# A change to a kernel

A Trainium2 kernel in raw Bass. Each change is traced through the code before it is run; then its result is given, and at the end why.

## The inputs

From the reference program:

~~~python
kernel_name = 'mk_seq_preln_d1_jaxref_r8_727b3c'
_drawn_inputs = setup_inputs
def setup_inputs(seed: int=0):
    np.random.seed(seed)
    _w = jnp.asarray
    def _L0_attn_setup():
        import jax, jax.numpy as jnp
        import numpy as np
        EMBED_DIM = 128
        NUM_HEADS = 16
        HEAD_DIM = EMBED_DIM // NUM_HEADS
        FEATURE_EPS = 1e-06
        DEN_EPS = 1e-06
        key = jax.random.key(seed)
        k_x, k_qw, k_qb, k_ow, k_ob = jax.random.split(key, 5)
        b, l = (2, 256)
        x = jax.random.normal(k_x, (b, l, EMBED_DIM), dtype=jnp.float32)
        s = 1.0 / np.sqrt(EMBED_DIM)
        qkv_w = jax.random.uniform(k_qw, (3 * EMBED_DIM, EMBED_DIM), minval=-s, maxval=s, dtype=jnp.float32)
        qkv_b = jax.random.uniform(k_qb, (3 * EMBED_DIM,), minval=-s, maxval=s, dtype=jnp.float32)
        out_w = jax.random.uniform(k_ow, (EMBED_DIM, EMBED_DIM), minval=-s, maxval=s, dtype=jnp.float32)
        out_b = jax.random.uniform(k_ob, (EMBED_DIM,), minval=-s, maxval=s, dtype=jnp.float32)
        return {'x': x, 'qkv_w': qkv_w, 'qkv_b': qkv_b, 'out_w': out_w, 'out_b': out_b}
    _L0_attn_in = _L0_attn_setup()
    def _L0_ffn_setup():
        import jax, jax.numpy as jnp
        import numpy as np
        B, S, D, E, K = (4, 256, 128, 8, 2)
        H = 4 * D
        key = jax.random.key(seed)
        k0, k1, k2, k3 = jax.random.split(key, 4)
        x = jax.random.normal(k0, (B, S, D), dtype=jnp.float32)
        router_w = jax.random.normal(k1, (E, D), dtype=jnp.float32) * 0.02
        w1 = jax.random.normal(k2, (E, H, D), dtype=jnp.float32) * 0.02
        w2 = jax.random.normal(k3, (E, D, H), dtype=jnp.float32) * 0.02
        return {'x': x, 'router_w': router_w, 'w1': w1, 'w2': w2}
    _L0_ffn_in = _L0_ffn_setup()
    _d = {'L0_attn_x': _L0_attn_in['x'], 'L0_attn_qkv_w': _L0_attn_in['qkv_w'], 'L0_attn_qkv_b': _L0_attn_in['qkv_b'], 'L0_attn_out_w': _L0_attn_in['out_w'], 'L0_attn_out_b': _L0_attn_in['out_b'], 'L0_ffn_router_w': _L0_ffn_in['router_w'], 'L0_ffn_w1': _L0_ffn_in['w1'], 'L0_ffn_w2': _L0_ffn_in['w2']}
    _x0 = _d['L0_attn_x']
    _d['L0_attn_x'] = jax.random.normal(jax.random.fold_in(jax.random.key(seed), 1), (4, 512, 128), dtype=_x0.dtype)
    del _x0
    return _d
def setup_inputs(seed=0):
    import zlib
    import numpy as np
    out = dict(_drawn_inputs(seed))
    spreads = {}
    factors = {'L0_ffn_router_w': 5.241, 'L0_ffn_w1': 4.622, 'L0_ffn_w2': 4.574}
    for name, (base, spread) in spreads.items():
        noise = np.random.default_rng([zlib.crc32(name.encode()), seed]).standard_normal(out[name].shape)
        drawn = base * np.exp(spread * noise) if base else spread * noise
        out[name] = jnp.asarray(drawn.astype(out[name].dtype))
    for name, factor in factors.items():
        out[name] = (out[name] * factor).astype(out[name].dtype)
    return out
~~~

## The kernel

This version passes the check below. Parts that the changes do not touch are left out, as marked.

~~~python
from contextlib import ExitStack
import numpy as np
import concourse.bass as bass
from concourse import mybir
P = 128
F32 = mybir.dt.float32
F32R = mybir.dt.float32r
BF16 = mybir.dt.bfloat16
I32 = mybir.dt.int32
ALU = mybir.AluOpType
ACT = mybir.ActivationFunctionType
AX = mybir.AxisListType
B, L, D = 4, 512, 128
HEADS, HD = 16, 8
E, H, TOPK = 8, 512, 2
T = B * L
TB = L // P
NT = T // P
HC = H // P
# ... lines 20 to 25 stand in the diff
KVS, CUMS, PRODS = 4, 3, 3
RING = 6
def constants():
    i = np.arange(P)
    tok = (np.arange(NT)[None, :, None] * P + i[:, None, None] + T * np.arange(TOPK)[None, None, :])
# ... lines 31 to 44 left out
def block_kernel(nc, x, qkv_wT, qkv_bT, out_wT, out_b, router_wT, w1T, w2T, const, out):
    with ExitStack() as ctx:
        def sb(name, shape, dt=F32):
            return ctx.enter_context(nc.sbuf_tensor(name, shape, dt))
        def sem(name):
            return ctx.enter_context(nc.semaphore(name))
        ps = ctx.enter_context(nc.psum_tensor("ps", [P, 8, 512], F32))
# ... lines 52 to 57 stand in the diff
            cs[name] = cst[:, at:at + width]
            at += width
        x_tok = sb("x_tok", [P, NT, D])
        x2 = sb("x2", [P, NT, D])
        rows = sb("rows", [P, NT, TOPK, ROW])
# ... lines 63 to 67 left out
        w1 = sb("w1", [P, E * H])
# ... lines 69 to 72 left out
        earlier = sb("earlier", [P, P], BF16)
        ones = sb("ones", [P, P], BF16)
# ... lines 75 to 87 left out
        kv = sb("kv", [P, KVS, L])
        cum = sb("cum", [P, CUMS, L])
        prod = sb("prod", [P, PRODS, L])
        den = sb("den", [P, P])
        rden = sb("rden", [P, P])
# ... lines 93 to 101 stand in the diff
        sel = sb("sel", [P, TB, TOPK, E])
        below = sb("below", [P, TB, E + TOPK])
        expd = sb("expd", [P, TB, E + TOPK])
# ... lines 105 to 115 stand in the diff
        tiles_at = sb("tiles_at", [P, E])
        pad_row = sb("pad_row", [P, E], I32)
        ahead = sb("ahead", [P, E, TILES])
# ... lines 119 to 124 stand in the diff
        padding = sb("padding", [P, ROW])
        xs = [sb(f"xs{i}", [P, ROW]) for i in range(RING)]
        dest = [sb(f"dest{i}", [P, 1], I32) for i in range(RING)]
        ys = [sb(f"ys{i}", [P, D]) for i in range(RING)]
        xsT = [sb(f"xsT{i}", [P, P]) for i in range(2)]
        w1e = [sb(f"w1e{i}", [P, H]) for i in range(2)]
# ... lines 131 to 137 left out
        s_x = [sem(f"s_xload{b}") for b in range(B)]
        s_wa, s_cst, s_w1, s_w2 = sem("s_wa"), sem("s_cst"), sem("s_w1"), sem("s_w2")
        s_set_dve, s_set_pool = sem("s_set_dve"), sem("s_set_pool")
        s_st1, s_mv1, s_rs1, s_xn1 = sem("s_st1"), sem("s_mv1"), sem("s_rs1"), sem("s_xn1")
        s_xTp, s_xT, s_qp, s_kp, s_vp = sem("s_xTp"), sem("s_xT"), sem("s_qp"), sem("s_kp"), sem("s_vp")
        s_q, s_k, s_vh, s_vl = sem("s_q"), sem("s_k"), sem("s_vh"), sem("s_vl")
        s_repp, s_rep, s_kv_p, s_kv_d, s_cum = sem("s_repp"), sem("s_rep"), sem("s_kv_p"), sem("s_kv_d"), sem("s_cum")
        s_keps, s_prod, s_sum = sem("s_keps"), sem("s_prod"), sem("s_sum")
        s_den, s_rden, s_rdp, s_rdr = sem("s_den"), sem("s_rden"), sem("s_rdp"), sem("s_rdr")
        s_att, s_yp, s_xb, s_x2 = sem("s_att"), sem("s_yp"), sem("s_xb"), sem("s_x2")
# ... lines 148 to 154 stand in the diff
        s_hidp, s_hid, s_resp, s_res, s_dest = sem("s_hidp"), sem("s_hid"), sem("s_resp"), sem("s_res"), sem("s_dest")
# ... lines 156 to 162 stand in the diff
        def later(b, s, n):
            b, s = divmod(STEPS * b + s + n, STEPS)
            return (b, s) if b < B else None
        def pool_makes(step):
# ... lines 167 to 172 stand in the diff
        @block.sync
        def _(sp):
            sp.dma_start(x_tok[:, 0:TB, :], x_v[0]).then_inc(s_x[0], 16)
            sp.dma_start(cst[:], const).then_inc(s_cst, 16)
            for dst, src in ((w_qkv, qkv_wT), (b_qkv, qkv_bT), (w_out, out_wT), (b_out, out_b), (w_rt, router_wT)):
                sp.dma_start(dst[:], src).then_inc(s_wa, 16)
            for b in range(1, B):
# ... lines 180 to 201 stand in the diff
                load(j, j % RING, j // RING)
            for t in range(RING):
                sp.wait_ge(s_ys[t], 16 * len(range(t, TILES, RING)))
            for b in range(B):
                sp.dma_start(yk[:, 0, TB * b:TB * b + TB, :], results_v[b][:, 0]).then_inc(s_back[b], 16)
                sp.dma_start(yk[:, 1, TB * b:TB * b + TB, :], results_v[b][:, 1]).then_inc(s_back[b], 16)
            for b in range(B):
                sp.wait_ge(s_fin, b + 1)
                sp.dma_start(out_v[b], x2[:, TB * b:TB * b + TB, :]).then_inc(s_out, 16)
            sp.wait_ge(s_out, 16 * B)
        @block.gpsimd
        def _(pool):
# ... lines 214 to 232 left out
            def key_value(b, s):
# ... lines 234 to 238 left out
                pool.tensor_tensor(kv[:, g % KVS], kT[:, b % 2], vrep[:, kvs_before(b, s, True) % 2],
                                   ALU.mult).then_inc(s_kv_p, 1)
            def back(b):
                if b > 0:
                    pool.wait_ge(s_xn2, TB * b)
                layernorm_scale(1, b, s_mv2, s_rs2)
            def sort(b, i):
                if i == 0:
                    pool.wait_ge(s_rt, ROUTE * (b + 1))
                    pool.wait_ge(s_xn2, TB * (b + 1))
                    pool.wait_ge(s_set_dve, 4)
                t, k = TB * b + i // TOPK, i % TOPK
# ... lines 251 to 262 stand in the diff
                if s in POOL_KVS:
                    key_value(0, s)
            for b in range(B):
                for s in range(STEPS):
                    if pool_makes(later(b, s, 3)):
                        key_value(*later(b, s, 3))
                    if s == 1 and b + 1 < B:
                        front(b + 1)
                    if s == 3 and b >= 1:
# ... lines 272 to 283 stand in the diff
                pool.wait_ge(s_dest, j + 1)
                pool.wait_ge(s_res, j + 1)
                pool.reg_add(last_row, zero, TOPK * T - 1)
                pool.indirect_dma_start(
# ... lines 288 to 296 stand in the diff
                send(j, j % RING, j // RING)
            for b in range(B):
                pool.wait_ge(s_back[b], 32)
                here = slice(TB * b, TB * b + TB)
                pool.tensor_tensor(yk[:, 0, here, :], yk[:, 0, here, :], yk[:, 1, here, :], ALU.add).then_inc(s_add, 1)
        @block.scalar
        def _(act):
# ... lines 304 to 311 left out
            def front_xT(b):
                act.wait_ge(s_xTp, b + 1)
                if b > 0:
                    act.wait_ge(s_vp, b)
                act.copy(xnT[:], ps[:, XK_B]).then_inc(s_xT, 1)
            def front_qkv(b):
# ... lines 318 to 326 left out
                act.activation(v_hi[:, b % 2], ps[:, QV_B], ACT.Identity, bias=b_qkv[:, 2:3]).then_inc(s_vh, 1)
            def replicated(b, s):
# ... lines 329 to 333 left out
                act.copy(vrep[:, here % 2], ps[:, REP_B + g % REPS]).then_inc(s_rep, 1)
            def rden_out(b):
                act.wait_ge(s_rdp, b + 1)
# ... lines 337 to 346 stand in the diff
            def back_x2T(b):
                act.wait_ge(s_x2Tp, b + 1)
                if b > 0:
                    act.wait_ge(s_lgp, b)
                act.copy(xn2T[:], ps[:, BACK_B]).then_inc(s_x2T, 1)
# ... lines 352 to 359 stand in the diff
            front_norm(0)
            front_xT(0)
# ... lines 362 to 365 left out
            for b in range(B):
                for s in range(STEPS):
                    if pool_makes(later(b, s, 3)):
# ... lines 369 to 378 stand in the diff
                        back_x2T(b - 1)
                    if s == 5 and b >= 1:
                        back_logits(b - 1)
                    if s == 5:
# ... lines 383 to 392 stand in the diff
                    act.wait_ge(s_hidp, j - 1)
                act.copy(xsT[t % 2][:], ps[:, ROWS_B + t % 2, 0:P]).then_inc(s_rowsT, 1)
            def hidden(j, t):
                act.wait_ge(s_hidp, j + 1)
                if not isinstance(j, int) or j >= 2:
                    act.wait_ge(s_resp, j - 1)
# ... lines 399 to 408 stand in the diff
            for j in range((TILES - 3) // 2 * 2, TILES):
                hidden(j, j)
                if j + 2 < TILES:
                    rows_out(j + 2, j)
        @block.tensor
        def _(pe):
            def front_transpose(b):
# ... lines 416 to 420 left out
                for t in range(TB):
                    mm = pe.transpose(ps[:, XK_B, P * t:P * t + P], xn[:, t], cs["ident"])
# ... lines 423 to 449 left out
            def sum_dims(b, s):
                n = STEPS * b + s
                pe.wait_ge(s_prod, n + 1)
                if s == 0:
                    if b > 0:
                        pe.wait_ge(s_rdr, b)
                    for t in range(TB):
                        mm = pe.matmul(ps[32 * t:32 * t + 32, DEN_B, 0:P], cs["head"],
# ... lines 458 to 466 left out
            def replicate_rden(b):
                pe.wait_ge(s_rden, b + 1)
                pe.wait_ge(s_set_dve, 3)
                for t in range(TB):
                    mm = pe.matmul(ps[:, DEN_B, P * t:P * t + P], spread_den[:, t].rearrange("p h e -> p (h e)"),
                                   rden[:], start=True, stop=True)
                mm.then_inc(s_rdp, 1)
# ... lines 474 to 480 stand in the diff
                mm.then_inc(s_yp, 1)
            def back_transpose(b):
                pe.wait_ge(s_x2, b + 1)
                pe.wait_ge(s_xn2, TB * (b + 1))
                for t in range(TB):
                    mm = pe.transpose(ps[:, BACK_B, P * t:P * t + P], rows[:, TB * b + t, 0, 0:D], cs["ident"])
                mm.then_inc(s_x2Tp, 1)
            def back_logits(b):
                pe.wait_ge(s_x2T, b + 1)
                for t in range(TB):
                    mm = pe.matmul(ps[:, BACK_B, E * t:E * t + E], xn2T[:, P * t:P * t + P], w_rt[:],
# ... lines 492 to 512 stand in the diff
                replicate(0, s)
            for b in range(B):
                for s in range(STEPS):
                    ahead_step = later(b, s, 4)
                    if ahead_step is not None and ahead_step[1] > 0:
# ... lines 518 to 524 left out
                    if s == 3 and b >= 1:
                        back_transpose(b - 1)
                    if s == 4:
# ... lines 528 to 549 stand in the diff
                if not isinstance(j, int) or j >= 2:
                    pe.wait_ge(s_hid, j - 1)
                for c in range(HC):
                    mm = pe.matmul(ps[:, HID_B + t % 2, P * c:P * c + P], w1e[t % 2][:, P * c:P * c + P],
# ... lines 554 to 559 stand in the diff
                    pe.wait_ge(s_res, j - 1)
                for c in range(HC):
                    mm = pe.matmul(ps[:, RES_B + t % 2, 0:D], hid[t % 2][:, P * c:P * c + P],
# ... lines 563 to 577 stand in the diff
                    down(m * RING + t, t)
            for j in range(TILES // RING * RING, TILES):
                if j + 1 < TILES:
# ... lines 581 to 585 left out
        def _(dve):
# ... lines 587 to 644 left out
            def back_divide(b):
                dve.wait_ge(s_sum, STEPS * (b + 1))
                dve.wait_ge(s_rdr, b + 1)
                if b > 0:
                    dve.wait_ge(s_yp, b)
                dve.tensor_tensor(attT[:], ps[:, NUM_B], rden_rep[:], ALU.mult).then_inc(s_att, 1)
            def back_residual(b):
                dve.wait_ge(s_yp, b + 1)
                dve.wait_ge(s_xb, b + 1)
                here = x2[:, TB * b:TB * b + TB, :]
                dve.tensor_tensor(here, ps[:, BACK_B].rearrange("p (t d) -> p t d", d=D), here, ALU.add).then_inc(s_x2, 1)
            def back_statistics(b):
                dve.wait_ge(s_x2, b + 1)
                if b > 0:
                    dve.wait_ge(s_rs2, LN_STEPS * b)
                statistics(x2, 1, b, s_st2, s_mv2)
            def spread_e(ap, n):
                return ap.unsqueeze(2).to_broadcast([P, TB, n])
            falling = cs["falling"].unsqueeze(1).to_broadcast([P, TB, E])
            def pick(n, k, values):
                if n == 0:
                    return dve.tensor_reduce(tops[:, :, k], values, AX.X, ALU.max)
                if n == 1:
                    return dve.tensor_tensor(hit[:], values, spread_e(tops[:, :, k], E), ALU.is_ge)
                if n == 2:
                    return dve.tensor_tensor(score[:], hit[:], falling, ALU.mult)
                if n == 3:
                    return dve.tensor_reduce(best[:], score[:], AX.X, ALU.max)
                return dve.tensor_tensor(sel[:, :, k], falling, spread_e(best[:], E), ALU.is_equal)
            def route(b, first, last):
                for n in range(first, last):
                    if n > 0 or b > 0:
                        dve.wait_ge(s_rt, ROUTE * b + n)
# ... lines 678 to 750 stand in the diff
            front_statistics(0)
            dve.tensor_tensor(gather[:], cs["head"][:, 0:HEADS].unsqueeze(1).unsqueeze(3).to_broadcast([P, HD, HEADS, HD]),
                              cs["eye"].rearrange("p (e f) -> p e f", e=HD).unsqueeze(2).to_broadcast([P, HD, HEADS, HD]),
                              ALU.mult).then_inc(s_set_dve, 1)
            dve.tensor_copy(spread_den[:], cs["ident"].rearrange("p (c k) -> p c k", c=TB)[:, :, 0:HEADS].unsqueeze(3)
# ... lines 756 to 761 stand in the diff
                if s not in POOL_KVS:
                    key_value(0, s)
            for b in range(B):
                for s in range(STEPS):
# ... lines 766 to 783 stand in the diff
                        den_max(b)
                    if s == 2 and b >= 1:
                        back_residual(b - 1)
                        back_statistics(b - 1)
                    if s == 3:
                        den_reciprocal(b)
# ... lines 790 to 827 stand in the diff
            for j in range(TILES // RING * RING, TILES):
                if j + 2 < TILES:
                    first_weights(j + 2, j)
                weigh(j, j % RING, j // RING)
            for b in range(B):
                dve.wait_ge(s_add, b + 1)
                here = x2[:, TB * b:TB * b + TB, :]
                dve.tensor_tensor(here, here, yk[:, 0, TB * b:TB * b + TB, :], ALU.add).then_inc(s_fin, 1)
# ... lines 836 to 859 left out
~~~

## The check

Each version is built for the chip and then run in the instruction-level simulator with its race detector on. The run must end, and the outputs must be finite and agree with the reference within bounds. A version can fail by a data race, a semaphore race, a deadlock, NaN or inf, wrong values, a read of memory that it has not written, or a refusal by the build. The simulator fills memory that was never written with NaN and refuses most reads of bytes that still belong to an earlier tile. The race detector takes semaphore waits and drains, with what follows from them, as order. Queue order serves between TensorE's matmuls and transposes, except in the row-tile case below; on another engine it does not order a compute instruction's write after an earlier compute instruction's read, whatever the distance. It also counts as data races, when nothing orders them, two engines on one PSUM bank and 32-partition quadrant, reads included; two matmuls from different row tiles of one tiling mode into one bank and quadrant; and two Pool instructions in which different Q7 cores both read or both write the same 16 partitions, the cores being counted from each operand's start partition. A wait on an engine's compute instruction covers its earlier compute instructions. Most reads of SBUF or PSUM bytes last written under another tensor's name are refused, padding included.

## Change 1, to the kernel above

~~~diff
--- before.py
+++ after.py
@@ -20,6 +20,9 @@
 STEPS = 1 + HD
 CAP = T + P
 TILES = (TOPK * T - E) // P + E
+FULL_AFTER = [-(-(TOPK * L * b - E * (P - 1)) // P) for b in (B - 2, B - 1)]
+PART_ENDS = (*FULL_AFTER, TILES)
+PARTS = len(PART_ENDS)
 ROW = D + 2
 NOWHERE = float(1 << 20)
 LN_EPS, FEATURE_EPS, DEN_EPS = 1e-5, 1e-6, 1e-6
@@ -52,6 +55,7 @@
         XK_B, QV_B, REP_B, NUM_B, DEN_B, BACK_B = 0, 1, 2, 5, 6, 7
         REPS = 3
         ROWS_B, HID_B, RES_B = 0, 2, 4
+        counts = ps[:, ROWS_B, 256:256 + E]
         cst = sb("cst", [P, sum(CONST_WIDTHS.values())])
         at, cs = 0, {}
         for name, width in CONST_WIDTHS.items():
@@ -93,9 +97,9 @@
         rden_rep = sb("rden_rep", [P, L])
         attT = sb("attT", [P, L])
         xn2T = sb("xn2T", [P, L])
-        logit = sb("logit", [P, TB, E])
+        score_all = sb("score_all", [P, TB, E + TOPK])
+        logit, tops = score_all[:, :, 0:E], score_all[:, :, E:]
         logit2 = sb("logit2", [P, TB, E])
-        tops = sb("tops", [P, TB, TOPK])
         hit = sb("hit", [P, TB, E])
         score = sb("score", [P, TB, E])
         best = sb("best", [P, TB])
@@ -105,11 +109,14 @@
         total = sb("total", [P, TB])
         rtotal = sb("rtotal", [P, TB])
         chosen = sb("chosen", [P, NT, E], BF16)
-        slot = sb("slot", [P, TB, E])
+        first_row = sb("first_row", [P, E], BF16)
         mine = sb("mine", [P, TB, TOPK, E])
         slots = sb("slots", [P, NT, TOPK], I32)
         count = sb("count", [P, E])
         count_up = sb("count_up", [P, E], I32)
+        taken = sb("taken", [P, E])
+        room = sb("room", [P, E])
+        took = sb("took", [P, E])
         tiles_i = sb("tiles_i", [P, E], I32)
         tiles_e = sb("tiles_e", [P, E])
         tiles_end = sb("tiles_end", [P, E])
@@ -119,6 +126,7 @@
         begun = sb("begun", [P, E, TILES])
         start_e = sb("start_e", [P, E, TILES])
         own = sb("own", [P, E, TILES])
+        behind = sb("behind", [P, E, TILES])
         begun_n = sb("begun_n", [P, TILES])
         tile_row = sb("tile_row", [P, TILES], I32)
         tile_w = sb("tile_w", [P, TILES], I32)
@@ -148,7 +156,8 @@
         s_st2, s_mv2, s_rs2, s_xn2 = sem("s_st2"), sem("s_mv2"), sem("s_rs2"), sem("s_xn2")
         s_x2Tp, s_x2T, s_lgp, s_lg = sem("s_x2Tp"), sem("s_x2T"), sem("s_lgp"), sem("s_lg")
         s_rt, s_exp, s_rank = sem("s_rt"), sem("s_exp"), sem("s_rank")
-        s_sort, s_cnt, s_tab, s_pad = sem("s_sort"), sem("s_cnt"), sem("s_tab"), sem("s_pad")
+        s_sort = [sem(f"s_sort{b}") for b in range(B)]
+        s_cnt, s_tab, s_pad = sem("s_cnt"), sem("s_tab"), sem("s_pad")
         s_xs = [sem(f"s_xs{i}") for i in range(RING)]
         s_ys = [sem(f"s_ys{i}") for i in range(RING)]
         s_rowsp, s_rowsT, s_w1e = sem("s_rowsp"), sem("s_rowsT"), sem("s_w1e")
@@ -156,7 +165,10 @@
         s_back = [sem(f"s_back{b}") for b in range(B)]
         s_add, s_fin, s_out = sem("s_add"), sem("s_fin"), sem("s_out")
         LN_STEPS = 4
-        ROUTE, TAB, RANKS_AT = 20, 15, 256
+        ROUTE, TAB, RANKS_AT = 18, 20, 256
+        TAB_ROWS = TAB - 3
+        PEELED = RING * -(-(FULL_AFTER[-1] + 1) // RING)
+        assert FULL_AFTER[-1] < PEELED and TILES - PEELED >= 3 and RING % 2 == 0
         POOL_KVS = (2, 4, 6, 8)
         def kvs_before(b, s, pool):
             return b * (len(POOL_KVS) if pool else HD - len(POOL_KVS)) + sum((t in POOL_KVS) == pool for t in range(1, s + 1))
@@ -167,6 +179,10 @@
             return step is not None and step[1] in POOL_KVS
         def dve_makes(step):
             return step is not None and step[1] > 0 and step[1] not in POOL_KVS
+        def table_ready(engine, j):
+            for part, begin in enumerate((0, *PART_ENDS[:-1])):
+                if isinstance(j, int) and j == begin:
+                    engine.wait_ge(s_tab, TAB * part + TAB_ROWS)
         def scans_before(g):
             return STEPS * (g // HD) + g % HD + 2
         block = ctx.enter_context(nc.Block())
@@ -180,22 +196,34 @@
                 sp.dma_start(x_tok[:, TB * b:TB * b + TB, :], x_v[b]).then_inc(s_x[b], 16)
             sp.dma_start(w1[:], w1T).then_inc(s_w1, 16)
             sp.dma_start(w2[:], w2T).then_inc(s_w2, 16)
-            sp.wait_ge(s_tab, 2)
-            for e in range(E):
+            def pad(e):
+                sp.wait_ge(s_tab, TAB * (PARTS - 1) + 2)
                 row = sp.value_load(pad_row[0:1, e:e + 1], min_val=e * CAP, max_val=e * CAP + T)
                 sp.dma_start(sorted_rows[bass.ds(row, P), :], padding[:]).then_inc(s_pad, 16)
-            sp.wait_ge(s_pad, 16 * E)
-            sp.wait_ge(s_sort, 16 * NT * TOPK)
-            sp.wait_ge(s_tab, TAB)
             def load(j, t, m):
-                if m is not None:
+                table_ready(sp, j)
+                if isinstance(j, int) and j == 0:
+                    for b in range(B - 2):
+                        sp.wait_ge(s_sort[b], 16 * TB * TOPK)
+                elif isinstance(j, int) and j == PART_ENDS[0]:
+                    sp.wait_ge(s_sort[B - 2], 16 * TB * TOPK)
+                elif isinstance(j, int) and j == PART_ENDS[1]:
+                    sp.wait_ge(s_sort[B - 1], 16 * TB * TOPK)
+                    sp.wait_ge(s_pad, 16 * E)
+                if not isinstance(m, int) or m > 0:
                     sp.wait_ge(s_res, j - RING + 1)
                     sp.wait_ge(s_dest, j - RING + 1)
                 row = sp.value_load(tile_row[0:1, bass.ds(j, 1)], min_val=0, max_val=E * CAP - P)
                 sp.dma_start(xs[t][:], sorted_rows[bass.ds(row, P), :]).then_inc(s_xs[t], 16)
-            for j in range(RING):
-                load(j, j, None)
-            with sp.Fori(1, TILES // RING) as m:
+            for j in range(PEELED):
+                if j == PART_ENDS[1] - 4:
+                    for e in range(0, E // 2):
+                        pad(e)
+                if j == PART_ENDS[1] - 2:
+                    for e in range(E // 2, E):
+                        pad(e)
+                load(j, j % RING, j // RING)
+            with sp.Fori(PEELED // RING, TILES // RING) as m:
                 for t in range(RING):
                     load(m * RING + t, t, m)
             for j in range(TILES // RING * RING, TILES):
@@ -251,12 +279,13 @@
                 pool.indirect_dma_start(
                     out=sorted_rows[:, :], out_offset=bass.IndirectOffsetOnAxis(ap=slots[:, t, k:k + 1], axis=0),
                     in_=rows[:, t, k, :], in_offset=None, bounds_check=E * CAP - 1,
-                    oob_is_err=False).then_inc(s_sort, 16)
+                    oob_is_err=False).then_inc(s_sort[b], 16)
             pool.memset(power[:], -0.5).then_inc(s_set_pool, 1)
+            pool.memset(taken[:], 0.0).then_inc(s_set_pool, 1)
             pool.memset(ones[:], 1.0).then_inc(s_set_pool, 1)
             pool.memset(padding[:, 0:D + 1], 0.0).then_inc(s_set_pool, 1)
             pool.memset(padding[:, D + 1:ROW], NOWHERE).then_inc(s_set_pool, 1)
-            pool.wait_ge(s_set_pool, 4)
+            pool.wait_ge(s_set_pool, 5)
             front(0)
             residual_bias(0)
             for s in (1, 2):
@@ -272,12 +301,11 @@
                         back(b - 1)
                     if s == 5 and b + 1 < B:
                         residual_bias(b + 1)
-                    if s >= 1 and b >= 2:
+                    if s >= 1 and 2 <= b < B - 1:
                         sort(b - 2, s - 1)
-            back(B - 1)
-            for b in (B - 2, B - 1):
-                for i in range(TB * TOPK):
-                    sort(b, i)
+                    if 1 <= s <= TB * TOPK // 2 and b == B - 1:
+                        sort(b - 2, 2 * s - 2)
+                        sort(b - 2, 2 * s - 1)
             zero, last_row = pool.alloc_register("row_zero"), pool.alloc_register("last_row")
             pool.reg_mov(zero, 0)
             def send(j, t, m):
@@ -288,9 +316,16 @@
                     out=results[:, :], out_offset=bass.IndirectOffsetOnAxis(ap=dest[t][:, 0:1], axis=0),
                     in_=ys[t][:], in_offset=None, bounds_check=last_row,
                     oob_is_err=False).then_inc(s_ys[t], 16)
-            for j in range(RING):
-                send(j, j, 0)
-            with pool.Fori(1, TILES // RING) as m:
+            for i in range(TB * TOPK):
+                if i == 4:
+                    back(B - 1)
+                sort(B - 2, i)
+            for j in range(PEELED):
+                if j == 6:
+                    for i in range(TB * TOPK):
+                        sort(B - 1, i)
+                send(j, j % RING, j // RING)
+            with pool.Fori(PEELED // RING, TILES // RING) as m:
                 for t in range(RING):
                     send(m * RING + t, t, m)
             for j in range(TILES // RING * RING, TILES):
@@ -337,10 +372,10 @@
                 if b > 0:
                     act.wait_ge(s_att, b)
                 act.copy(rden_rep[:], ps[:, DEN_B]).then_inc(s_rdr, 1)
-            def back_norm(b):
+            def back_norm(b, first=0, last=TB):
                 act.wait_ge(s_rs2, LN_STEPS * (b + 1))
                 act.wait_ge(s_x2, b + 1)
-                for t in range(TB):
+                for t in range(first, last):
                     src = x2[:, TB * b + t].unsqueeze(1).to_broadcast([P, TOPK, D])
                     act.activation(rows[:, TB * b + t, :, 0:D], src, ACT.Identity, bias=shift[:, 1, t:t + 1],
                                    scale=rstd[:, 1, t:t + 1]).then_inc(s_xn2, 1)
@@ -352,8 +387,8 @@
             def back_logits(b):
                 act.wait_ge(s_lgp, b + 1)
                 if b > 0:
-                    act.wait_ge(s_rt, ROUTE * (b - 1) + 12)
-                act.copy(logit[:], ps[:, BACK_B, 0:TB * E].rearrange("p (t e) -> p t e", e=E)).then_inc(s_lg, 1)
+                    act.wait_ge(s_rt, ROUTE * (b - 1) + 13)
+                act.copy(logit, ps[:, BACK_B, 0:TB * E].rearrange("p (t e) -> p t e", e=E)).then_inc(s_lg, 1)
             def back_exp(b):
                 act.wait_ge(s_rt, ROUTE * b + 13)
                 act.activation(expd[:], below[:], ACT.Exp).then_inc(s_exp, 1)
@@ -369,10 +404,10 @@
                         replicated(*later(b, s, 3))
                     if s == 2 and b + 1 < B:
                         front_norm(b + 1)
+                    if s == 3 and b + 1 < B:
+                        front_xT(b + 1)
                     if s == 3 and b >= 1:
                         back_norm(b - 1)
-                    if s == 3 and b + 1 < B:
-                        front_xT(b + 1)
                     if s == 4 and b + 1 < B:
                         front_qkv(b + 1)
                     if s == 4 and b >= 1:
@@ -383,10 +418,6 @@
                         rden_out(b)
                     if s == 8 and b >= 1:
                         back_exp(b - 1)
-            back_norm(B - 1)
-            back_x2T(B - 1)
-            back_logits(B - 1)
-            back_exp(B - 1)
             def rows_out(j, t):
                 act.wait_ge(s_rowsp, j + 1)
                 if not isinstance(j, int) or j >= 2:
@@ -399,10 +430,20 @@
                 act.activation(hid[t % 2][:], ps[:, HID_B + t % 2], ACT.Gelu).then_inc(s_hid, 1)
             rows_out(0, 0)
             rows_out(1, 1)
-            for j in range(2):
+            for j in range(PEELED):
                 hidden(j, j)
                 rows_out(j + 2, j + 2)
-            with act.Fori(1, (TILES - 3) // 2) as m:
+                if j == 1:
+                    back_norm(B - 1, 0, TB // 2)
+                if j == 2:
+                    back_norm(B - 1, TB // 2, TB)
+                if j == 3:
+                    back_x2T(B - 1)
+                if j == 4:
+                    back_logits(B - 1)
+                if j == 6:
+                    back_exp(B - 1)
+            with act.Fori(PEELED // 2, (TILES - 3) // 2) as m:
                 for t in range(2):
                     hidden(2 * m + t, t)
                     rows_out(2 * m + t + 2, t)
@@ -474,7 +515,7 @@
             def back_out(b):
                 pe.wait_ge(s_att, b + 1)
                 if b > 0:
-                    pe.wait_ge(s_rt, ROUTE * (b - 1) + 18)
+                    pe.wait_ge(s_rt, ROUTE * (b - 1) + 14)
                 for t in range(TB):
                     mm = pe.matmul(ps[:, BACK_B, D * t:D * t + D], attT[:, P * t:P * t + P], w_out[:],
                                    start=True, stop=True)
@@ -492,21 +533,38 @@
                                    start=True, stop=True)
                 mm.then_inc(s_lgp, 1)
             def back_rank(b):
-                pe.wait_ge(s_set_pool, 2)
-                pe.wait_ge(s_set_dve, 5)
+                pe.wait_ge(s_set_pool, 3)
+                pe.wait_ge(s_set_dve, 6)
                 pe.wait_ge(s_lg, b + 1)
-                pe.wait_ge(s_rt, ROUTE * b + 14)
+                pe.wait_ge(s_rt, ROUTE * b + 12)
                 at = ps[:, BACK_B, RANKS_AT:RANKS_AT + TB * E].rearrange("p (t e) -> p t e", e=E)
+                pe.matmul(at, ones[0:1, :], first_row[0:1, :].unsqueeze(1).to_broadcast([1, TB, E]), start=True,
+                          stop=False, skip_group_check=True)
                 for t in range(TB - 1):
                     n = TB - 1 - t
                     pe.matmul(at[:, t + 1:], ones[:], chosen[:, TB * b + t].unsqueeze(1).to_broadcast([P, n, E]),
-                              start=(t == 0), stop=False, skip_group_check=True)
+                              start=False, stop=False, skip_group_check=True)
                 for t in range(TB * b):
                     pe.matmul(at, ones[:], chosen[:, t].unsqueeze(1).to_broadcast([P, TB, E]), start=False,
                               stop=False, skip_group_check=True)
                 mm = pe.matmul(at, earlier[:], chosen[:, TB * b:TB * b + TB], start=False, stop=True,
                                skip_group_check=True)
                 mm.then_inc(s_rank, 1)
+            def count_rows(part):
+                batches = B - 2 + part
+                if part == 0:
+                    pe.wait_ge(s_k, B)
+                else:
+                    pe.wait_ge(s_tab, TAB * (part - 1) + 1)
+                pe.wait_ge(s_rt, ROUTE * (batches - 1) + 12)
+                for t in range(TB * batches):
+                    mm = pe.matmul(counts, ones[:], chosen[:, t], start=(t == 0), stop=(t == TB * batches - 1))
+                mm.then_inc(s_cnt, 1)
+            def rows_in(j, t, m):
+                pe.wait_ge(s_xs[t], 16 * (m + 1))
+                if not isinstance(j, int) or j >= 2:
+                    pe.wait_ge(s_rowsT, j - 1)
+                pe.transpose(ps[:, ROWS_B + t % 2, 0:P], xs[t][:, 0:D], cs["ident"]).then_inc(s_rowsp, 1)
             front_transpose(0)
             front_qkv(0)
             for s in (1, 2, 3):
@@ -528,22 +586,15 @@
                         replicate_rden(b)
                     if s == 4 and b >= 1:
                         back_logits(b - 1)
-                    if s == 8 and b >= 1:
+                    if s == 7 and b >= 1:
                         back_rank(b - 1)
+                    if s == 1 and b == B - 1:
+                        count_rows(0)
+                    if s == 8 and b == B - 1:
+                        count_rows(1)
+                        rows_in(0, 0, 0)
+                        rows_in(1, 1, 0)
                     sum_dims(b, s)
-            back_out(B - 1)
-            back_transpose(B - 1)
-            back_logits(B - 1)
-            back_rank(B - 1)
-            pe.wait_ge(s_rdr, B)
-            for t in range(NT):
-                mm = pe.matmul(ps[:, DEN_B, 0:E], ones[:], chosen[:, t], start=(t == 0), stop=(t == NT - 1))
-            mm.then_inc(s_cnt, 1)
-            def rows_in(j, t, m):
-                pe.wait_ge(s_xs[t], 16 * (m + 1))
-                if not isinstance(j, int) or j >= 2:
-                    pe.wait_ge(s_rowsT, j - 1)
-                pe.transpose(ps[:, ROWS_B + t % 2, 0:P], xs[t][:, 0:D], cs["ident"]).then_inc(s_rowsp, 1)
             def up(j, t):
                 pe.wait_ge(s_rowsT, j + 1)
                 pe.wait_ge(s_w1e, j + 1)
@@ -554,6 +605,7 @@
                                    xsT[t % 2][:], start=True, stop=True)
                 mm.then_inc(s_hidp, 1)
             def down(j, t):
+                table_ready(pe, j)
                 w = pe.value_load(tile_w[0:1, bass.ds(j, 1)], min_val=0, max_val=(E - 1) * H)
                 pe.wait_ge(s_hid, j + 1)
                 if not isinstance(j, int) or j >= 2:
@@ -563,15 +615,21 @@
                                    w2[:, bass.ds(w + D * c, D)], start=(c == 0), stop=(c == HC - 1))
                 mm.then_inc(s_resp, 1)
             pe.wait_ge(s_w2, 16)
-            pe.wait_ge(s_tab, TAB)
-            rows_in(0, 0, 0)
-            rows_in(1, 1, 0)
             up(0, 0)
-            for j in range(0, RING):
+            for j in range(PEELED):
+                if j == 0:
+                    back_out(B - 1)
                 up(j + 1, j + 1)
                 rows_in(j + 2, (j + 2) % RING, (j + 2) // RING)
+                if j == 3:
+                    back_transpose(B - 1)
+                if j == 4:
+                    back_logits(B - 1)
+                if j == 6:
+                    back_rank(B - 1)
+                    count_rows(2)
                 down(j, j)
-            with pe.Fori(1, TILES // RING) as m:
+            with pe.Fori(PEELED // RING, TILES // RING) as m:
                 for t in range(RING):
                     up(m * RING + t + 1, t + 1)
                     rows_in(m * RING + t + 2, (t + 2) % RING, m + (t + 2) // RING)
@@ -678,73 +736,108 @@
                     if n == 0:
                         dve.wait_ge(s_lg, b + 1)
                     if n < 5:
-                        ins = pick(n, 0, logit[:])
+                        ins = pick(n, 0, logit)
                     elif n == 5:
-                        ins = dve.scalar_tensor_tensor(out=logit2[:], in0=sel[:, :, 0], scalar=-3e38, in1=logit[:],
+                        ins = dve.scalar_tensor_tensor(out=logit2[:], in0=sel[:, :, 0], scalar=-3e38, in1=logit,
                                                        op0=ALU.mult, op1=ALU.add)
                     elif n < 11:
                         ins = pick(n - 6, 1, logit2[:])
                     elif n == 11:
+                        ins = dve.tensor_tensor(chosen[:, TB * b:TB * b + TB], sel[:, :, 0], sel[:, :, 1], ALU.add)
+                    elif n == 12:
                         if b > 0:
                             dve.wait_ge(s_exp, b)
-                        ins = dve.tensor_tensor(below[:, :, 0:E], logit[:], spread_e(tops[:, :, 0], E), ALU.subtract)
-                    elif n == 12:
-                        ins = dve.tensor_tensor(below[:, :, E:], tops[:], spread_e(tops[:, :, 0], TOPK), ALU.subtract)
+                        ins = dve.tensor_tensor(below[:], score_all[:], spread_e(tops[:, :, 0], E + TOPK), ALU.subtract)
                     elif n == 13:
-                        ins = dve.tensor_tensor(chosen[:, TB * b:TB * b + TB], sel[:, :, 0], sel[:, :, 1], ALU.add)
+                        dve.wait_ge(s_rank, b + 1)
+                        ranks = ps[:, BACK_B, RANKS_AT:RANKS_AT + TB * E].rearrange("p (t e) -> p t e", e=E)
+                        ins = dve.tensor_tensor(mine[:], ranks.unsqueeze(2).to_broadcast([P, TB, TOPK, E]), sel[:],
+                                                ALU.mult)
                     elif n == 14:
+                        ins = dve.tensor_reduce(slots[:, TB * b:TB * b + TB], mine[:], AX.X, ALU.max)
+                    elif n == 15:
                         dve.wait_ge(s_exp, b + 1)
                         ins = dve.tensor_reduce(total[:], expd[:, :, 0:E], AX.X, ALU.add)
-                    elif n == 15:
+                    elif n == 16:
                         ins = dve.reciprocal(rtotal[:], total[:])
-                    elif n == 16:
+                    else:
                         ins = dve.tensor_tensor(rows[:, TB * b:TB * b + TB, :, D], expd[:, :, E:],
                                                 spread_e(rtotal[:], TOPK), ALU.mult)
-                    elif n == 17:
-                        dve.wait_ge(s_rank, b + 1)
-                        ranks = ps[:, BACK_B, RANKS_AT:RANKS_AT + TB * E].rearrange("p (t e) -> p t e", e=E)
-                        ins = dve.tensor_tensor(slot[:], ranks, cs["first"].unsqueeze(1).to_broadcast([P, TB, E]), ALU.add)
-                    elif n == 18:
-                        ins = dve.tensor_tensor(mine[:], slot[:].unsqueeze(2).to_broadcast([P, TB, TOPK, E]), sel[:],
-                                                ALU.mult)
-                    else:
-                        ins = dve.tensor_reduce(slots[:, TB * b:TB * b + TB], mine[:], AX.X, ALU.max)
                     ins.then_inc(s_rt, 1)
-            def table(n):
+            def table_step(part, n):
+                begin, end = (0, *PART_ENDS)[part:part + 2]
+                tiles = end - begin
                 def by_tile(ap):
-                    return ap.unsqueeze(2).to_broadcast([P, E, TILES])
+                    return ap.unsqueeze(2).to_broadcast([P, E, tiles])
+                def to_front(ap):
+                    return ap[:, :, 0:tiles].rearrange("p e i -> p i e")
                 if n == 0:
-                    dve.wait_ge(s_cnt, 1)
-                    return dve.tensor_copy(count[:], ps[:, DEN_B, 0:E])
+                    dve.wait_ge(s_cnt, part + 1)
+                    return dve.tensor_copy(count[:], counts)
                 if n == 1:
                     return dve.tensor_tensor(pad_row[:], count[:], cs["first"], ALU.add)
                 if n == 2:
-                    return dve.tensor_scalar(count_up[:], count[:], float(P - 1), None, ALU.add)
+                    return dve.tensor_scalar(count_up[:], count[:], float(P - 1) if part == PARTS - 1 else 0.0, None,
+                                             ALU.add)
                 if n == 3:
                     return dve.tensor_single_scalar(tiles_i[:], count_up[:], 7, ALU.logical_shift_right)
                 if n == 4:
                     return dve.tensor_copy(tiles_e[:], tiles_i[:])
                 if n == 5:
+                    return dve.tensor_tensor(tiles_e[:], tiles_e[:], taken[:], ALU.subtract)
+                if n == 6:
                     return dve.tensor_tensor_scan(tiles_end[:], tiles_e[:], tiles_e[:], 0.0, ALU.add, ALU.bypass)
-                if n == 6:
+                if n == 7:
                     return dve.tensor_tensor(tiles_at[:], tiles_end[:], tiles_e[:], ALU.subtract)
-                if n == 7:
-                    return dve.tensor_tensor(ahead[:], cs["number"].unsqueeze(1).to_broadcast([P, E, TILES]),
+                if n == 8:
+                    return dve.tensor_tensor(ahead[:, :, 0:tiles],
+                                             cs["number"][:, 0:tiles].unsqueeze(1).to_broadcast([P, E, tiles]),
                                              by_tile(tiles_at[:]), ALU.subtract)
-                if n == 8:
-                    return dve.tensor_scalar(begun[:], ahead[:], 0.0, None, ALU.is_ge)
                 if n == 9:
-                    return dve.scalar_tensor_tensor(out=start_e[:], in0=ahead[:], scalar=float(P), in1=by_tile(count[:]),
-                                                    op0=ALU.mult, op1=ALU.min)
+                    return dve.tensor_scalar(begun[:, :, 0:tiles], ahead[:, :, 0:tiles], 0.0, None, ALU.is_ge)
                 if n == 10:
-                    return dve.tensor_tensor(start_e[:], start_e[:], by_tile(cs["first"]), ALU.add)
+                    return dve.tensor_tensor(behind[:, :, 0:tiles], ahead[:, :, 0:tiles], by_tile(taken[:]), ALU.add)
                 if n == 11:
-                    return dve.tensor_tensor(own[:], start_e[:], begun[:], ALU.mult)
+                    return dve.scalar_tensor_tensor(out=start_e[:, :, 0:tiles], in0=behind[:, :, 0:tiles],
+                                                    scalar=float(P), in1=by_tile(count[:]), op0=ALU.mult, op1=ALU.min)
                 if n == 12:
-                    return dve.tensor_reduce(tile_row[:], own[:].rearrange("p e i -> p i e"), AX.X, ALU.max)
+                    return dve.tensor_tensor(start_e[:, :, 0:tiles], start_e[:, :, 0:tiles], by_tile(cs["first"]),
+                                             ALU.add)
                 if n == 13:
-                    return dve.tensor_reduce(begun_n[:], begun[:].rearrange("p e i -> p i e"), AX.X, ALU.add)
-                return dve.tensor_scalar(tile_w[:], begun_n[:], float(H), float(-H), ALU.mult, ALU.add)
+                    return dve.tensor_tensor(own[:, :, 0:tiles], start_e[:, :, 0:tiles], begun[:, :, 0:tiles], ALU.mult)
+                if n == 14:
+                    return dve.tensor_reduce(tile_row[:, begin:end], to_front(own), AX.X, ALU.max)
+                if n == 15:
+                    return dve.tensor_reduce(begun_n[:, 0:tiles], to_front(begun), AX.X, ALU.add)
+                if n == 16:
+                    return dve.tensor_scalar(tile_w[:, begin:end], begun_n[:, 0:tiles], float(H), float(-H), ALU.mult,
+                                             ALU.add)
+                if n == 17:
+                    return dve.tensor_scalar(room[:], tiles_at[:], -1.0, float(tiles), ALU.mult, ALU.add)
+                if n == 18:
+                    return dve.scalar_tensor_tensor(out=took[:], in0=room[:], scalar=0.0, in1=tiles_e[:], op0=ALU.max,
+                                                    op1=ALU.min)
+                return dve.tensor_tensor(taken[:], taken[:], took[:], ALU.add)
+            def table(part, first, last):
+                for n in range(first, last):
+                    if part == 0 and n == 0:
+                        dve.wait_ge(s_set_pool, 2)
+                    else:
+                        dve.wait_ge(s_tab, TAB * part + n)
+                    table_step(part, n).then_inc(s_tab, 1)
+            def first_weights(j, t):
+                table_ready(dve, j)
+                w = dve.value_load(tile_w[0:1, bass.ds(j, 1)], min_val=0, max_val=(E - 1) * H)
+                if not isinstance(j, int) or j >= 2:
+                    dve.wait_ge(s_hidp, j - 1)
+                dve.tensor_copy(w1e[t % 2][:], w1[:, bass.ds(w, H)]).then_inc(s_w1e, 1)
+            def weigh(j, t, m):
+                dve.wait_ge(s_xs[t], 16 * (m + 1))
+                if not isinstance(m, int) or m > 0:
+                    dve.wait_ge(s_ys[t], 16 * m)
+                dve.tensor_copy(dest[t][:], xs[t][:, D + 1:D + 2]).then_inc(s_dest, 1)
+                dve.wait_ge(s_resp, j + 1)
+                dve.tensor_scalar(ys[t][:], ps[:, RES_B + t % 2, 0:D], xs[t][:, D:D + 1], None, ALU.mult).then_inc(s_res, 1)
             dve.wait_ge(s_cst, 16)
             dve.tensor_copy(spread[:], cs["ident"].rearrange("p (h e) -> p e h", e=HD).unsqueeze(3)
                             .to_broadcast([P, HD, HEADS, HD])).then_inc(s_set_dve, 1)
@@ -756,6 +849,7 @@
                             .to_broadcast([P, TB, HEADS, HD])).then_inc(s_set_dve, 1)
             dve.tensor_copy(rows[:, :, :, D + 1], cs["dest"].rearrange("p (t k) -> p t k", k=TOPK)).then_inc(s_set_dve, 1)
             dve.tensor_copy(earlier[:], cs["earlier"]).then_inc(s_set_dve, 1)
+            dve.tensor_copy(first_row[:], cs["first"]).then_inc(s_set_dve, 1)
             keys_eps(0)
             front_vlo(0)
             for s in (1, 2):
@@ -766,18 +860,38 @@
                     scan(b, s)
                     if s == 0 and b >= 2:
                         route(b - 2, 15, 16)
+                    if b == B - 1 and 2 <= s <= 5:
+                        table(0, 5 * (s - 2), 5 * (s - 2) + 2)
+                    if s == 6 and b >= 1:
+                        route(b - 1, 0, 2)
+                    if s == 7 and b >= 1:
+                        route(b - 1, 5, 7)
+                    if s == 8 and b >= 1:
+                        route(b - 1, 12, 13)
                     if s > 0 or b > 0:
                         product(*later(b, s, -1))
                     if s == 0 and b >= 2:
                         route(b - 2, 16, 17)
+                    if b == B - 1 and 2 <= s <= 5:
+                        table(0, 5 * (s - 2) + 2, 5 * (s - 2) + 4)
+                    if s == 6 and b >= 1:
+                        route(b - 1, 2, 4)
+                    if s == 7 and b >= 1:
+                        route(b - 1, 7, 9)
                     if dve_makes(later(b, s, 2)):
                         key_value(*later(b, s, 2))
                     if s == 0 and b >= 2:
                         route(b - 2, 17, 18)
+                    if b == B - 1 and 2 <= s <= 5:
+                        table(0, 5 * (s - 2) + 4, 5 * (s - 2) + 5)
+                    if s == 6 and b >= 1:
+                        route(b - 1, 4, 5)
+                    if s == 7 and b >= 1:
+                        route(b - 1, 9, 12)
+                    if s == 8 and b >= 1:
+                        route(b - 1, 13, 15)
                     if s == 0 and b + 1 < B:
                         front_statistics(b + 1)
-                    if s == 0 and b >= 2:
-                        route(b - 2, 18, ROUTE)
                     if s == 1 and b >= 1:
                         back_divide(b - 1)
                     if s == 2:
@@ -790,38 +904,29 @@
                     if s == 5 and b + 1 < B:
                         keys_eps(b + 1)
                         front_vlo(b + 1)
-                    if s >= 6 and b >= 1:
-                        route(b - 1, 5 * (s - 6), 5 * (s - 5))
+            route(B - 2, 15, ROUTE)
             product(B - 1, HD)
-            back_divide(B - 1)
-            route(B - 2, 15, ROUTE)
-            back_residual(B - 1)
-            back_statistics(B - 1)
-            route(B - 1, 0, ROUTE)
-            for n in range(TAB):
-                if n > 0:
-                    dve.wait_ge(s_tab, n)
-                table(n).then_inc(s_tab, 1)
-            def first_weights(j, t):
-                w = dve.value_load(tile_w[0:1, bass.ds(j, 1)], min_val=0, max_val=(E - 1) * H)
-                if not isinstance(j, int) or j >= 2:
-                    dve.wait_ge(s_hidp, j - 1)
-                dve.tensor_copy(w1e[t % 2][:], w1[:, bass.ds(w, H)]).then_inc(s_w1e, 1)
-            def weigh(j, t, m):
-                dve.wait_ge(s_xs[t], 16 * (m + 1))
-                if not isinstance(m, int) or m > 0:
-                    dve.wait_ge(s_ys[t], 16 * m)
-                dve.tensor_copy(dest[t][:], xs[t][:, D + 1:D + 2]).then_inc(s_dest, 1)
-                dve.wait_ge(s_resp, j + 1)
-                dve.tensor_scalar(ys[t][:], ps[:, RES_B + t % 2, 0:D], xs[t][:, D:D + 1], None, ALU.mult).then_inc(s_res, 1)
             dve.wait_ge(s_w1, 16)
-            dve.wait_ge(s_tab, TAB)
             first_weights(0, 0)
             first_weights(1, 1)
-            for j in range(RING):
+            back_divide(B - 1)
+            for j in range(PEELED):
                 first_weights(j + 2, j)
-                weigh(j, j, 0)
-            with dve.Fori(1, TILES // RING) as m:
+                if j == 0:
+                    back_residual(B - 1)
+                    back_statistics(B - 1)
+                if j in (1, 2, 3):
+                    table(1, 7 * (j - 1), min(7 * j, TAB))
+                if j == 4:
+                    route(B - 1, 0, 12)
+                if j == 5:
+                    route(B - 1, 12, 13)
+                if j == 6:
+                    route(B - 1, 13, ROUTE)
+                if j in (7, 8, 9, 10):
+                    table(2, 5 * (j - 7), min(5 * (j - 6), TAB_ROWS))
+                weigh(j, j % RING, j // RING)
+            with dve.Fori(PEELED // RING, TILES // RING) as m:
                 for t in range(RING):
                     first_weights(m * RING + t + 2, t)
                     weigh(m * RING + t, t, m)
~~~

### Trace

1. Hunks in order.
- Constants: FULL_AFTER, PART_ENDS, PARTS.
- `counts` moves to bank ROWS_B = 0, columns 256 to 263.
- `logit` and `tops` become views of `score_all`. `first_row` (BF16), `taken`, `room`, `took` and `behind` are new, and `slot` goes.
- `s_sort` is split per batch. ROUTE is 18, TAB 20, TAB_ROWS 17, and PEELED and `table_ready` are new.
- SP: loads are gated per part, with pads between them. Pool: `taken` memset, sorts spread out, sends peeled.
- ACT: batch 3's back stages move into the peeled loop.
- PE: the `first_row` matmul, `count_rows`, an early `rows_in`, a peeled loop.
- DVE: reordered route and table, peeled loop.

2. Constants. TILES = 4088 // 128 + 8 = 39. FULL_AFTER = ceil(1032/128) = 9 and ceil(2056/128) = 17, so PART_ENDS = (9, 17, 39). PEELED = 6 * ceil(18/6) = 18. The assert holds: 17 < 18 and 39 - 18 = 21. Fori trips run 3..5 for six-way loops and 9..17 for ACT. ACT's peeled loop ends with rows_out(19), and m = 9 begins with hidden(18), so the loops meet.

3. Is `first_row` exact in BF16? CAP = 2176 = 17 * 128, and `pad_row` is bounded from e * CAP. 7 * 17 = 119 fits the significand. The copy is the sixth s_set_dve increment and `back_rank` waits for 6. `ones` is now the third Pool memset and PE waits for 3. `taken` is the second, and table(0, 0) waits for 2. These closures are complete.

4. Does the rank reach DVE in time? n == 11 writes `chosen` (count 12), which `back_rank` awaits. n == 12 writes `below` (13), which `back_exp` awaits. n == 13 reads the ranks (14), which the next `back_out` awaits. `back_logits` on ACT waits for 13, after n == 12 has read all of `score_all`. n == 13 multiplies ranks that already include the first row, and the max gives the slot. Route calls cover 0..5, 5..12, 12..15 and 15..18, each once.

5. Does the order of the stages lock up? SP load(9) needs s_tab >= 20 + 17 = 37. DVE issues table(1, 14, 20) at j = 3 before weigh(3), while load(9) needs s_res >= 4. PE at j = 6 needs s_rt >= 54 + 12, produced at DVE j = 4, which needs s_lg 4 from ACT j = 4. DVE n == 13 at j = 6 needs s_rank 4, and PE reaches `back_rank` after up(7), whose w1e count 8 comes from DVE j = 5. Pool sort(3) before send(6) needs s_rt 72, made at DVE j = 6 before weigh(6). load(17) needs s_tab 57, made at DVE j = 10. No cycle appears.

6. Bank 0 before the tail. `count_rows(0)` runs at b = 3, s = 1 with `pe.wait_ge(s_k, B)`, after batch 3's keys have left XK_B. DVE copies `counts` as table(0, 0). `rows_in(0, 0, 0)` needs s_xs[0], which goes back to s_tab >= 17, so that DVE read is finished. `rows_in(1, 1, 0)` writes bank 1, QV_B; DVE's front_vlo(3) precedes the table on its queue. Both close.

7. Bank 0 during the tail: does the second read of `counts` meet the row tiles? `count_rows(1)` at s = 8 leaves counts in bank 0. DVE reads them with `dve.tensor_copy(count[:], counts)` in `table(1, 0, 7)` at j = 1. Its predecessors on DVE are first_weights(2), back_residual, back_statistics, weigh(0) and first_weights(3). Their waits include s_hidp >= 2 (up(1)) and s_resp >= 1 (down(0)). Through up(1), s_rowsT >= 2 is known; through down(0), s_hid >= 1. ACT's rows_out(2), `act.copy(xsT[t % 2][:], ps[:, ROWS_B + t % 2, 0:P])`, reads bank 0 and comes after hidden(0). It raises s_rowsT to 3, which only up(2) awaits, later than down(0). From the other side, rows_out(2) waits for s_rowsp 3 and s_hidp 1, neither following from DVE's table(1, 0). Nothing orders the two reads, and both span all four quadrants of bank 0.

8. PE against that same read. rows_in(4), issued at PE j = 2, writes bank 0. It waits for s_rowsT >= 3 and s_xs[4] >= 16, and load(4) has no s_res wait. Before it, up(3) needs s_w1e >= 4, raised by first_weights(3), which DVE issues before table(1, 0). down(1) needs no s_res, since that wait starts at j = 2. The transpose into bank 0 can therefore run with DVE's copy of `counts`. Column disjointness gives no cover: the Trainium skill, on PSUM, says collisions go by bank and quadrant, whichever bytes are touched.

9. `count_rows(2)` at PE j = 6. PE issues rows_in(8) into bank 0, then back_rank(3), then `count_rows(2)`, again writing bank 0. Its waits are s_tab >= 21 and s_rt >= 66, with s_lg 4 known from back_rank. ACT raises s_lg to 4 at j = 4, while rows_out(8) is at ACT j = 6. rows_out(8) waits only for s_rowsp 9 and s_hidp 7. Thus PE writes counts into bank 0 while ACT may be copying tile 8 from it. The old code counted into DEN_B = 6 after `pe.wait_ge(s_rdr, B)`, and both moved away together. This is a second site of the same kind.

10. Remaining places. `tops` and `logit` are written in full before `below` subtracts [P, TB, 10] from matching shapes. The K = 1 matmul and the 128-row matmuls use different row extents, hence not two row tiles of one mode. `taken` sums min(max(room, 0), tiles_e), a consistent split over parts. New buffers `ahead`/`behind` are of size 8 * 39 * 4 = 1248 bytes, small growth. Full tiles only are loaded before the pads are awaited at load(17). These give no earlier fault.

11. Weighing. The arithmetic, semaphore counts and progress hold. The shared use of bank 0 for row tiles and for `counts` does not: rows_out(2) and rows_in(4) against DVE's table(1, 0), and rows_out(8) against `count_rows(2)`, lack any ordering chain. The race detector counts such pairs, reads included, so a PSUM data race is the expected first failure, met in the first peeled trips.

Verdict before the run: it fails with a data race (chance of passing: 8 in 100).

### Result

The version failed with a data race.

~~~text
PsumBankConflict: PSUM bank conflict (core 0): DVE READ(ps) and the earlier Activation READ(ps) both use PSUM bank 0, partitions 0-31, and nothing orders them: the earlier instruction is Activation instruction #77 and engine DVE is only synchronized with Activation instructions through #76.
Prior Instruction I-1255 : ACT TensorCopy wait:S[s_hidp]>=1 out=[dt.float32@xsT0_set:[[128, 128], [1, 128]]] in=[dt.float32@ps_set:[[4096, 128], [1, 128]]]  update:S[s_rowsT]++1
Current Instruction I-3859 : DVE TensorCopy wait:S[s_cnt]>=2 out=[dt.float32@count_set:[[8, 128], [1, 8]]] in=[dt.float32@ps_set+256:[[4096, 128], [1, 8]]]  update:S[s_tab]++1
~~~

## Trying a fix

Step 7 found it: ACT #77, s_hidp>=1, is rows_out(2) reading bank 0; DVE's s_cnt>=2 read at column 256 is table(1, 0). Parts 1 and 2 need a bank without row tiles; DEN_B is free after s_rdr B, which also clears steps 8 and 9.

~~~diff
--- before.py
+++ after.py
@@ -56,5 +56,5 @@
         REPS = 3
         ROWS_B, HID_B, RES_B = 0, 2, 4
-        counts = ps[:, ROWS_B, 256:256 + E]
+        counts = [ps[:, bank, 256:256 + E] for bank in (XK_B, DEN_B, DEN_B)]
         cst = sb("cst", [P, sum(CONST_WIDTHS.values())])
         at, cs = 0, {}
@@ -556,8 +556,10 @@
                     pe.wait_ge(s_k, B)
                 else:
+                    pe.wait_ge(s_rdr, B)
                     pe.wait_ge(s_tab, TAB * (part - 1) + 1)
                 pe.wait_ge(s_rt, ROUTE * (batches - 1) + 12)
                 for t in range(TB * batches):
-                    mm = pe.matmul(counts, ones[:], chosen[:, t], start=(t == 0), stop=(t == TB * batches - 1))
+                    mm = pe.matmul(counts[part], ones[:], chosen[:, t], start=(t == 0),
+                                   stop=(t == TB * batches - 1))
                 mm.then_inc(s_cnt, 1)
             def rows_in(j, t, m):
@@ -774,5 +776,5 @@
                 if n == 0:
                     dve.wait_ge(s_cnt, part + 1)
-                    return dve.tensor_copy(count[:], counts)
+                    return dve.tensor_copy(count[:], counts[part])
                 if n == 1:
                     return dve.tensor_tensor(pad_row[:], count[:], cs["first"], ALU.add)
~~~

Part 0 stays in bank 0, where rows_in(0) already follows its read through s_tab. Parts 1 and 2 use bank 6, entered after s_rdr 4 and reused after s_tab 21. The new wait is for ACT's rden_out(3), likely at s == 5, so PE at s == 8 should not lock up. The tail beyond trip 1 has not been proven by the run, and a later race may still be hidden there. Chance of passing: 79 in 100.

The patched version passed the check.

The pass confirms that the reported conflict is gone and that the new wait does not deadlock. The patched version was not run on a chip. The patch cures the fault, since the counts of parts 1 and 2 leave the banks of the row tiles. It gives up letting `count_rows(1)` start before ACT's `rden_out(3)` is done. For part 2 the repeated `s_rdr` wait adds nothing. The try calls the place of `rden_out(3)` only likely, but the printed lines give it: on ACT `rden_out(b)` stands under `if s == 5:`, and on PE `replicate_rden(b)`, which it awaits, stands under `if s == 4:`, before `count_rows(1)` at `s == 8`.

## Why change 1 failed

The rule stands in the stated check, and the Trainium skill on PSUM agrees: two engines collide by bank and quadrant, reads included, disjoint columns too. If the two overlap, a chip reports status 1004 and may return wrong data, so harm is real.

In the passing kernel the single count went to `DEN_B` after `pe.wait_ge(s_rdr, B)`, in a bank that no row tile uses.

The trace in hindsight. Step 7 decided it and named the reported pair. Its words "which only up(2) awaits" are false: `rows_in(4)` also waits for `s_rowsT` 3, as step 8 says; both come after `down(0)`, so the finding stands. Step 10 calls `ahead` a new buffer; it stands in the passing kernel, and only `behind` is new. The other sites, in steps 8 and 9, follow from the code but no run shows them; the patched version has neither, since those counts use bank 6. Step 6 rests on left-out lines for who raises `s_k` and for the early readers of banks 0 and 1; the patched version keeps part 0 in bank 0, and its pass supports that step. The pass also supports steps 2 to 5 on arithmetic and progress.

To carry over. When a change moves a small PSUM result into unused columns of a bank that a running pipeline still uses, check every pair of accesses by two different engines to that bank and quadrant, reads against reads included, for an order that semaphore waits or drains give.
